# Synchronisation of the shared PSUM banks in the final chunk of a hand-scheduled CIN and MLP tower kernel

A Trainium2 kernel in raw Bass, reviewed for correctness before it was run.

## The reference

~~~python
import numpy as np
import jax
import jax.numpy as jnp
def _softmax(x, axis=-1):
    return jax.nn.softmax(x, axis=axis)
def _gelu(x):
    return jax.nn.gelu(x, approximate=True)
def _silu(x):
    return jax.nn.silu(x)
def _sigmoid(x):
    return jax.nn.sigmoid(x)
def _layernorm(x, axis=-1, eps=1e-05):
    m = jnp.mean(x, axis=axis, keepdims=True)
    v = jnp.var(x, axis=axis, keepdims=True)
    return (x - m) / jnp.sqrt(v + eps)
def _scatter_add(tgt, idx, src, axis=0):
    return tgt.at[idx].add(src)
def _segment_sum(src, seg, n):
    return jax.ops.segment_sum(src, seg, n)
kernel_name = 'mk_dlrm_tower_d1_rec_r8_ae8b43'
def setup_inputs(seed: int=0):
    np.random.seed(seed)
    _w = jnp.asarray
    def _rec_inputs():
        import jax
        import jax.numpy as jnp
        _tk = jax.random.key(seed)
        dense_ctx = jax.random.normal(jax.random.fold_in(_tk, 190), (512, 16), jnp.float32)
        ids = jnp.stack([jax.random.randint(jax.random.fold_in(_tk, 200 + f), (512,), 0, v, jnp.int32) for f, v in enumerate([12500, 12500, 1000, 1250, 1250, 1000, 1250, 125000, 125000, 1000, 125000, 125000, 1250, 125000, 1250, 1000, 1250, 12500, 1000, 12500, 125000, 1250, 1250, 12500, 1000, 1000, 12500, 1250, 12500, 125000, 125000, 12500, 125000, 125000, 1250, 12500, 12500, 1250, 1000])], axis=1)
        tbl_0 = 0.05 * jax.random.normal(jax.random.fold_in(_tk, 500 + 0), (12500, 16), jnp.float32)
        tbl_1 = 0.05 * jax.random.normal(jax.random.fold_in(_tk, 500 + 1), (12500, 16), jnp.float32)
        tbl_2 = 0.05 * jax.random.normal(jax.random.fold_in(_tk, 500 + 2), (1000, 16), jnp.float32)
        tbl_3 = 0.05 * jax.random.normal(jax.random.fold_in(_tk, 500 + 3), (1250, 16), jnp.float32)
        tbl_4 = 0.05 * jax.random.normal(jax.random.fold_in(_tk, 500 + 4), (1250, 16), jnp.float32)
        tbl_5 = 0.05 * jax.random.normal(jax.random.fold_in(_tk, 500 + 5), (1000, 16), jnp.float32)
        tbl_6 = 0.05 * jax.random.normal(jax.random.fold_in(_tk, 500 + 6), (1250, 16), jnp.float32)
        tbl_7 = 0.05 * jax.random.normal(jax.random.fold_in(_tk, 500 + 7), (125000, 16), jnp.float32)
        tbl_8 = 0.05 * jax.random.normal(jax.random.fold_in(_tk, 500 + 8), (125000, 16), jnp.float32)
        tbl_9 = 0.05 * jax.random.normal(jax.random.fold_in(_tk, 500 + 9), (1000, 16), jnp.float32)
        tbl_10 = 0.05 * jax.random.normal(jax.random.fold_in(_tk, 500 + 10), (125000, 16), jnp.float32)
        tbl_11 = 0.05 * jax.random.normal(jax.random.fold_in(_tk, 500 + 11), (125000, 16), jnp.float32)
        tbl_12 = 0.05 * jax.random.normal(jax.random.fold_in(_tk, 500 + 12), (1250, 16), jnp.float32)
        tbl_13 = 0.05 * jax.random.normal(jax.random.fold_in(_tk, 500 + 13), (125000, 16), jnp.float32)
        tbl_14 = 0.05 * jax.random.normal(jax.random.fold_in(_tk, 500 + 14), (1250, 16), jnp.float32)
        tbl_15 = 0.05 * jax.random.normal(jax.random.fold_in(_tk, 500 + 15), (1000, 16), jnp.float32)
        tbl_16 = 0.05 * jax.random.normal(jax.random.fold_in(_tk, 500 + 16), (1250, 16), jnp.float32)
        tbl_17 = 0.05 * jax.random.normal(jax.random.fold_in(_tk, 500 + 17), (12500, 16), jnp.float32)
        tbl_18 = 0.05 * jax.random.normal(jax.random.fold_in(_tk, 500 + 18), (1000, 16), jnp.float32)
        tbl_19 = 0.05 * jax.random.normal(jax.random.fold_in(_tk, 500 + 19), (12500, 16), jnp.float32)
        tbl_20 = 0.05 * jax.random.normal(jax.random.fold_in(_tk, 500 + 20), (125000, 16), jnp.float32)
        tbl_21 = 0.05 * jax.random.normal(jax.random.fold_in(_tk, 500 + 21), (1250, 16), jnp.float32)
        tbl_22 = 0.05 * jax.random.normal(jax.random.fold_in(_tk, 500 + 22), (1250, 16), jnp.float32)
        tbl_23 = 0.05 * jax.random.normal(jax.random.fold_in(_tk, 500 + 23), (12500, 16), jnp.float32)
        tbl_24 = 0.05 * jax.random.normal(jax.random.fold_in(_tk, 500 + 24), (1000, 16), jnp.float32)
        tbl_25 = 0.05 * jax.random.normal(jax.random.fold_in(_tk, 500 + 25), (1000, 16), jnp.float32)
        tbl_26 = 0.05 * jax.random.normal(jax.random.fold_in(_tk, 500 + 26), (12500, 16), jnp.float32)
        tbl_27 = 0.05 * jax.random.normal(jax.random.fold_in(_tk, 500 + 27), (1250, 16), jnp.float32)
        tbl_28 = 0.05 * jax.random.normal(jax.random.fold_in(_tk, 500 + 28), (12500, 16), jnp.float32)
        tbl_29 = 0.05 * jax.random.normal(jax.random.fold_in(_tk, 500 + 29), (125000, 16), jnp.float32)
        tbl_30 = 0.05 * jax.random.normal(jax.random.fold_in(_tk, 500 + 30), (125000, 16), jnp.float32)
        tbl_31 = 0.05 * jax.random.normal(jax.random.fold_in(_tk, 500 + 31), (12500, 16), jnp.float32)
        tbl_32 = 0.05 * jax.random.normal(jax.random.fold_in(_tk, 500 + 32), (125000, 16), jnp.float32)
        tbl_33 = 0.05 * jax.random.normal(jax.random.fold_in(_tk, 500 + 33), (125000, 16), jnp.float32)
        tbl_34 = 0.05 * jax.random.normal(jax.random.fold_in(_tk, 500 + 34), (1250, 16), jnp.float32)
        tbl_35 = 0.05 * jax.random.normal(jax.random.fold_in(_tk, 500 + 35), (12500, 16), jnp.float32)
        tbl_36 = 0.05 * jax.random.normal(jax.random.fold_in(_tk, 500 + 36), (12500, 16), jnp.float32)
        tbl_37 = 0.05 * jax.random.normal(jax.random.fold_in(_tk, 500 + 37), (1250, 16), jnp.float32)
        tbl_38 = 0.05 * jax.random.normal(jax.random.fold_in(_tk, 500 + 38), (1000, 16), jnp.float32)
        _rk = jax.random.fold_in(_tk, 7)
        W_top1 = 0.05 * jax.random.normal(jax.random.fold_in(_tk, 801), (400, 512), jnp.float32)
        W_top2 = 0.0441942 * jax.random.normal(jax.random.fold_in(_tk, 802), (512, 256), jnp.float32)
        W_top3 = 0.0625 * jax.random.normal(jax.random.fold_in(_tk, 803), (256, 1), jnp.float32)
        b_top1 = jnp.zeros((512,), jnp.float32)
        b_top2 = jnp.zeros((256,), jnp.float32)
        return (dense_ctx, ids, tbl_0, tbl_1, tbl_2, tbl_3, tbl_4, tbl_5, tbl_6, tbl_7, tbl_8, tbl_9, tbl_10, tbl_11, tbl_12, tbl_13, tbl_14, tbl_15, tbl_16, tbl_17, tbl_18, tbl_19, tbl_20, tbl_21, tbl_22, tbl_23, tbl_24, tbl_25, tbl_26, tbl_27, tbl_28, tbl_29, tbl_30, tbl_31, tbl_32, tbl_33, tbl_34, tbl_35, tbl_36, tbl_37, tbl_38, W_top1, b_top1, W_top2, b_top2, W_top3)
    dense_ctx, ids, tbl_0, tbl_1, tbl_2, tbl_3, tbl_4, tbl_5, tbl_6, tbl_7, tbl_8, tbl_9, tbl_10, tbl_11, tbl_12, tbl_13, tbl_14, tbl_15, tbl_16, tbl_17, tbl_18, tbl_19, tbl_20, tbl_21, tbl_22, tbl_23, tbl_24, tbl_25, tbl_26, tbl_27, tbl_28, tbl_29, tbl_30, tbl_31, tbl_32, tbl_33, tbl_34, tbl_35, tbl_36, tbl_37, tbl_38, W_top1, b_top1, W_top2, b_top2, W_top3 = _rec_inputs()
    def _L0_rec_setup():
        import jax, jax.numpy as jnp
        import numpy as np
        B, F0, D = (512, 39, 16)
        CIN = [128, 128, 128]
        def _cin_layer(X0, Xi, W, b):
            H = W.shape[0]
            F0_, Fi = (X0.shape[1], Xi.shape[1])
            Wr = W.reshape(H, F0_, Fi)
            return jnp.einsum('hjk,bjd,bkd->bhd', Wr, X0, Xi) + b[None, :, None]
        key = jax.random.key(seed)
        ks = jax.random.split(key, 4)
        x = jax.random.normal(ks[0], (B, F0, D), dtype=jnp.float32)
        fields = [F0] + CIN
        inp = {'embedded_features': x}
        for i in range(len(CIN)):
            cin = F0 * fields[i]
            cout = fields[i + 1]
            kw = jax.random.fold_in(ks[1], i)
            inp[f'W{i}'] = jax.random.normal(kw, (cout, cin), dtype=jnp.float32) / np.sqrt(cin)
            inp[f'b{i}'] = jnp.zeros((cout,), dtype=jnp.float32)
        return inp
    _L0_rec_all = _L0_rec_setup()
    _L0_rec_in = {k: v for k, v in _L0_rec_all.items() if k in ('W0', 'b0', 'W1', 'b1', 'W2', 'b2')}
    del _L0_rec_all
    return {'dense_ctx': dense_ctx, 'ids': ids, 'tbl_0': tbl_0, 'tbl_1': tbl_1, 'tbl_2': tbl_2, 'tbl_3': tbl_3, 'tbl_4': tbl_4, 'tbl_5': tbl_5, 'tbl_6': tbl_6, 'tbl_7': tbl_7, 'tbl_8': tbl_8, 'tbl_9': tbl_9, 'tbl_10': tbl_10, 'tbl_11': tbl_11, 'tbl_12': tbl_12, 'tbl_13': tbl_13, 'tbl_14': tbl_14, 'tbl_15': tbl_15, 'tbl_16': tbl_16, 'tbl_17': tbl_17, 'tbl_18': tbl_18, 'tbl_19': tbl_19, 'tbl_20': tbl_20, 'tbl_21': tbl_21, 'tbl_22': tbl_22, 'tbl_23': tbl_23, 'tbl_24': tbl_24, 'tbl_25': tbl_25, 'tbl_26': tbl_26, 'tbl_27': tbl_27, 'tbl_28': tbl_28, 'tbl_29': tbl_29, 'tbl_30': tbl_30, 'tbl_31': tbl_31, 'tbl_32': tbl_32, 'tbl_33': tbl_33, 'tbl_34': tbl_34, 'tbl_35': tbl_35, 'tbl_36': tbl_36, 'tbl_37': tbl_37, 'tbl_38': tbl_38, 'W_top1': W_top1, 'b_top1': b_top1, 'W_top2': W_top2, 'b_top2': b_top2, 'W_top3': W_top3, 'L0_rec_W0': _L0_rec_in['W0'], 'L0_rec_b0': _L0_rec_in['b0'], 'L0_rec_W1': _L0_rec_in['W1'], 'L0_rec_b1': _L0_rec_in['b1'], 'L0_rec_W2': _L0_rec_in['W2'], 'L0_rec_b2': _L0_rec_in['b2']}
def reference(dense_ctx, ids, tbl_0, tbl_1, tbl_2, tbl_3, tbl_4, tbl_5, tbl_6, tbl_7, tbl_8, tbl_9, tbl_10, tbl_11, tbl_12, tbl_13, tbl_14, tbl_15, tbl_16, tbl_17, tbl_18, tbl_19, tbl_20, tbl_21, tbl_22, tbl_23, tbl_24, tbl_25, tbl_26, tbl_27, tbl_28, tbl_29, tbl_30, tbl_31, tbl_32, tbl_33, tbl_34, tbl_35, tbl_36, tbl_37, tbl_38, W_top1, b_top1, W_top2, b_top2, W_top3, L0_rec_W0, L0_rec_b0, L0_rec_W1, L0_rec_b1, L0_rec_W2, L0_rec_b2):
    import jax
    import jax.numpy as jnp
    def _L0_rec_ref(embedded_features, W0, b0, W1, b1, W2, b2):
        import jax, jax.numpy as jnp
        import numpy as np
        B, F0, D = (512, 39, 16)
        CIN = [128, 128, 128]
        def _cin_layer(X0, Xi, W, b):
            H = W.shape[0]
            F0_, Fi = (X0.shape[1], Xi.shape[1])
            Wr = W.reshape(H, F0_, Fi)
            return jnp.einsum('hjk,bjd,bkd->bhd', Wr, X0, Xi) + b[None, :, None]
        X0 = embedded_features
        Ws = [(W0, b0), (W1, b1), (W2, b2)]
        Xi = X0
        res = []
        for W, b in Ws:
            Xi = _cin_layer(X0, Xi, W, b)
            res.append(Xi.sum(axis=2))
        return jnp.concatenate(res, axis=1)
    e = jnp.stack([tbl_0[ids[:, 0]], tbl_1[ids[:, 1]], tbl_2[ids[:, 2]], tbl_3[ids[:, 3]], tbl_4[ids[:, 4]], tbl_5[ids[:, 5]], tbl_6[ids[:, 6]], tbl_7[ids[:, 7]], tbl_8[ids[:, 8]], tbl_9[ids[:, 9]], tbl_10[ids[:, 10]], tbl_11[ids[:, 11]], tbl_12[ids[:, 12]], tbl_13[ids[:, 13]], tbl_14[ids[:, 14]], tbl_15[ids[:, 15]], tbl_16[ids[:, 16]], tbl_17[ids[:, 17]], tbl_18[ids[:, 18]], tbl_19[ids[:, 19]], tbl_20[ids[:, 20]], tbl_21[ids[:, 21]], tbl_22[ids[:, 22]], tbl_23[ids[:, 23]], tbl_24[ids[:, 24]], tbl_25[ids[:, 25]], tbl_26[ids[:, 26]], tbl_27[ids[:, 27]], tbl_28[ids[:, 28]], tbl_29[ids[:, 29]], tbl_30[ids[:, 30]], tbl_31[ids[:, 31]], tbl_32[ids[:, 32]], tbl_33[ids[:, 33]], tbl_34[ids[:, 34]], tbl_35[ids[:, 35]], tbl_36[ids[:, 36]], tbl_37[ids[:, 37]], tbl_38[ids[:, 38]]], axis=1)
    z = _L0_rec_ref(e, L0_rec_W0, L0_rec_b0, L0_rec_W1, L0_rec_b1, L0_rec_W2, L0_rec_b2)
    z = z.reshape(z.shape[0], -1)
    h = jnp.concatenate([z, dense_ctx], axis=1)
    h = jnp.maximum(h @ W_top1 + b_top1, 0.0)
    h = jnp.maximum(h @ W_top2 + b_top2, 0.0)
    y = h @ W_top3
    return y
_drawn_inputs = setup_inputs
def setup_inputs(seed=0):
    import zlib
    import numpy as np
    out = dict(_drawn_inputs(seed))
    spreads = {'b_top1': (0.0, 0.1),
     'b_top2': (0.0, 0.1),
     'L0_rec_b0': (0.0, 0.1),
     'L0_rec_b1': (0.0, 0.1),
     'L0_rec_b2': (0.0, 0.1)}
    factors = {'tbl_0': 8.0,
     'tbl_1': 6.075,
     'tbl_2': 5.1,
     'tbl_3': 6.831,
     'tbl_4': 8.0,
     'tbl_5': 8.0,
     'tbl_6': 8.0,
     'tbl_7': 6.927,
     'tbl_8': 8.0,
     'tbl_9': 8.0,
     'tbl_10': 8.0,
     'tbl_11': 6.592,
     'tbl_12': 8.0,
     'tbl_13': 8.0,
     'tbl_14': 4.221,
     'tbl_15': 5.579,
     'tbl_16': 8.0,
     'tbl_17': 8.0,
     'tbl_18': 8.0,
     'tbl_19': 6.178,
     'tbl_20': 7.348,
     'tbl_21': 8.0,
     'tbl_22': 8.0,
     'tbl_23': 8.0,
     'tbl_24': 8.0,
     'tbl_25': 7.241,
     'tbl_26': 5.867,
     'tbl_27': 8.0,
     'tbl_28': 8.0,
     'tbl_29': 8.0,
     'tbl_30': 6.525,
     'tbl_31': 6.621,
     'tbl_32': 8.0,
     'tbl_33': 7.391,
     'tbl_34': 8.0,
     'tbl_35': 6.407,
     'tbl_36': 7.873,
     'tbl_37': 6.567,
     'tbl_38': 8.0,
     'L0_rec_W0': 3.29}
    for name, (base, spread) in spreads.items():
        noise = np.random.default_rng([zlib.crc32(name.encode()), seed]).standard_normal(out[name].shape)
        drawn = base * np.exp(spread * noise) if base else spread * noise
        out[name] = jnp.asarray(drawn.astype(out[name].dtype))
    for name, factor in factors.items():
        out[name] = (out[name] * factor).astype(out[name].dtype)
    return out
~~~

## The kernel before

This version failed with a data race:

~~~text
PsumBankConflict: PSUM bank conflict (core 0): PE WRITE(quad_ps) and the earlier Activation READ(quad_ps) both use PSUM bank 0, partitions 0-31, and nothing orders them: the earlier instruction is Activation instruction #1655 and engine PE is only synchronized with Activation instructions through #1653. Two engines may not access one 2048-byte PSUM bank within the same 32-partition quadrant at the same time, reads included and whether or not their bytes overlap (here partitions 0-127 on Activation and 0-127 on PE): the bank is one single-ported RAM per partition and the hardware does not arbitrate. On trn2 the NEFF runs to completion and NRT reports TRAINIUM_NC_ERROR_TYPE_PSUM_COLLISION (NRT_EXEC_COMPLETED_WITH_ERR, code 1004), a colliding read can return corrupted data and a colliding Activation or DVE write is mostly dropped; measured for every pairing of a PE write, an Activation read or write and a DVE read or write in one block, clean across quadrants and across banks. Order the two with a semaphore wait, or put them on different banks. (neuron-cc's scheduler fences such pairs, in a pass concourse does not run; Tile serializes the accesses to each PSUM bank.)
Prior Instruction I-9157 : ACT TensorCopy out=[dt.float32@z_set+980:[[1536, 128], [8, 2], [1, 4]]] in=[dt.float32@quad_ps_set+39:[[512, 128], [40, 8]]]  update:S[g_stored]++1
[cut]
~~~

Parts that the change does not touch are left out, as marked.

~~~python
from contextlib import ExitStack
import numpy as np
import concourse.bass as bass
from concourse import mybir
F32 = mybir.dt.float32
F32R = mybir.dt.float32r
I32 = mybir.dt.int32
ALU = mybir.AluOpType
ACT = mybir.ActivationFunctionType
AX_X = mybir.AxisListType.X
VOCABS = [12500, 12500, 1000, 1250, 1250, 1000, 1250, 125000, 125000, 1000, 125000, 125000, 1250,
          125000, 1250, 1000, 1250, 12500, 1000, 12500, 125000, 1250, 1250, 12500, 1000, 1000, 12500,
          1250, 12500, 125000, 125000, 12500, 125000, 125000, 1250, 12500, 12500, 1250, 1000]
B, FIELDS, D, H = 512, 39, 16, 128
CTX = 16
N1, N2 = 512, 256
COLS = B * D
CW = 512
CHUNKS = COLS // CW
CB = CW // D
HALF_CHUNKS = CHUNKS // 2
HB = B // 2
BLK_B = 128 // D
BLKS = CW // 128
PAIRS = BLKS // 2
HALF_B = BLK_B // 2
SHIFTS = FIELDS // 2 + 1
SPT = 128 // FIELDS
PK = SPT * FIELDS
QT = -(-SHIFTS // SPT)
QT_LAST = (SPT - 1) * FIELDS
X_ROWS = FIELDS + SPT * QT - 1
DUP = X_ROWS - FIELDS
XC = X_ROWS * CW
GF = 512 // H
GROUPS = -(-FIELDS // GF)
D_GROUPS = (1, 4, 6, 9)
A_GROUPS = (0, 2, 3, 5, 7, 8)
ND, NA = len(D_GROUPS), len(A_GROUPS)
D_RING, A_RING = 2, 3
ADDS = 4
KEEP = NA - ADDS
PARTS_LEFT = 2 + KEEP * GF
PARTS = [(0, HALF_CHUNKS), (HALF_CHUNKS, CHUNKS - 4), (CHUNKS - 4, CHUNKS)]
PART_AT = {HALF_CHUNKS: 0, CHUNKS - 1: 1}
FPG = 128 // CB
GATHERS = -(-FIELDS // FPG)
HALF_G = GATHERS // 2
LAST_G = CB * (FIELDS - FPG * (GATHERS - 1))
# ... lines 50 to 54 left out
BUFS = 2
# ... lines 56 to 58 left out
TRANSPOSE_AT, STORE_XT_AT = (1, 3), (1, 2)
LAYER2_AT, STORE_Z3_AT = (1, 6), (1, 3)
G_AT, STORE_G_AT = (3, 3), {(3, 3): 0, (3, 4): 1}
LAST_G_AT, STORE_LAST_G_AT = (1, 0), {(1, 0): 1, (1, 1): 0}
REDUCE_AT, FIRST_REDUCE_AT = 1, 2
# ... lines 64 to 66 left out
PRODUCTS_AT = {(0, 3): (0,), (1, 0): (1,), (1, 2): (2,), (1, 3): (3,), (2, 0): (4, 5), (2, 2): (6,)}
LATE_PRODUCTS_AT = {(1, 0): (0,), (1, 2): (1, 2), (1, 3): (3,), (2, 0): (4,), (2, 2): (5,), (2, 3): (6,)}
FIRST_TILES = 4
ROWS_AT, LATE_ROWS_AT = (0, 5), (1, 0)
LATE = (1,)
FIRST_TRANSPOSE_AT, FIRST_STORE_XT_AT = {(0, 4): (1,), (1, 4): (2, 3)}, {(0, 2): (1,), (1, 2): (2, 3)}
FIRST_BATCHES = (1, 2, 4, 4)
FIRST_L0_AT, FIRST_HIGH_X1_AT = 5, 3
FIRST_G_AT, FIRST_STORE_G_AT = (3, 8), (3, 5)
SECOND_TRANSPOSE_AT, SECOND_STORE_XT_AT, SECOND_ROWS_AT = (2, 7), (2, 5), (2, 4)
SECOND_L0_AT = {(3, 1): 0, (3, 2): 1, (3, 3): 2, (3, 4): 3, (3, 5): 4, (3, 6): 5, (3, 7): 6}
SECOND_HIGH_X1_AT, FIRST_SUM_X1_AT = (3, 4), (2, 1)
FIRST_DIAG_AT = {(0, 1): 1, (1, 1): 2, (1, 3): 3}
FIRST_PRODUCTS_AT = {(0, 2): 2, (0, 3): 3}
SECOND_PRODUCTS_AT = {(2, 2): (0,), (2, 3): (1, 2), (3, 0): (3, 4), (3, 1): (5, 6)}
WARM_UP = 8
GATHER_AT = ((0, 1), (0, 3), (1, 1), (1, 2), (1, 3), (2, 1), (2, 3), (3, 1), (3, 2), (3, 3))
FIRST_GATHER_AT = 3 * ((0, 3),) + 3 * ((1, 3),) + 4 * ((2, 3),) + ((3, 0), (3, 1), (3, 2)) + 2 * ((3, 3),)
# ... lines 85 to 89 left out
D_FIELDS = [j for g in D_GROUPS for j in fields_of(g)]
D_ENDS = [sum(len(fields_of(g)) for g in D_GROUPS[:d + 1]) for d in range(ND)]
NDF = len(D_FIELDS)
# ... lines 93 to 101 left out
def build(nc, picks0, picks, tables, x_first, x_rows, w0a, w0b, w1, w2, biases, b1_row, ctx_in, wt1, wt1c, bt1, wt2, bt2, wt3,
          ident_in, mask_in, out):
    with ExitStack() as stack:
        def sb(name, shape, dt=F32):
            return stack.enter_context(nc.sbuf_tensor(name, shape, dt))
        def ps(name):
            return stack.enter_context(nc.psum_tensor(name, [128, 512], F32))
        def sem(name):
            return stack.enter_context(nc.semaphore(name))
# ... lines 111 to 181 left out
        x2t_ready = sem("x2t_ready")
        g_ready, g_stored = sem("g_ready"), sem("g_stored")
        z3_ready, z3_stored = sem("z3_ready"), sem("z3_stored")
        mlp_ready, mlp_stored = sem("mlp_ready"), sem("mlp_stored")
# ... lines 186 to 266 left out
        def _(sp):
# ... lines 268 to 320 left out
            def copy_diag(n, u, pair):
                transposed_now, taken_before = value(stored(n)), value(PAIRS * (n - 1) + pair + 1)
                sp.wait_ge(xt_ready, transposed_now)
                sp.wait_ge(g_ready, taken_before)
# ... lines 325 to 377 left out
        def _(dve):
# ... lines 379 to 434 left out
            def reduce_parts(n, i):
# ... lines 436 to 439 left out
                if not is_zero(n):
                    dve.wait_ge(g_ready, PAIRS * (n - 1) + i // 2 + 1)
                nc.vector.tensor_reduce(x2t[:, i, :], left[:, :, :], AX_X, ALU.add).then_inc(x2t_ready, 1)
            def first_body():
                for i in range(BLKS):
                    for d in range(ND):
                        add_group(0, 0, i, d)
                        if i < BLKS - 1 and d == 1:
                            low_first(i + 1)
                        if (i, d) in FIRST_DIAG_AT:
                            diag_first(FIRST_DIAG_AT[i, d])
                        if i > 0 and d == FIRST_REDUCE_AT:
                            reduce_parts(0, i - 1)
                        if (i, d) == FIRST_SUM_X1_AT:
                            sum_x1(0)
                        if (i, d) in FIRST_PRODUCTS_AT:
                            multiply_first(FIRST_PRODUCTS_AT[i, d])
                        for t in SECOND_PRODUCTS_AT.get((i, d), ()):
                            multiply_l0(1, t)
            def body(n, u, last=False):
                late = is_late(n)
                low_x1_at = (PART_LOW_X1_AT if isinstance(n, int) and n in PART_AT else
                             LATE_LOW_X1_AT if late else LOW_X1_AT)
                products_at = LATE_PRODUCTS_AT if late else PRODUCTS_AT
                for i in range(BLKS):
                    for d in range(ND):
                        add_group(n, u, i, d)
                        if d == (FIRST_REDUCE_AT if i == 0 and isinstance(n, int) and n == 1 else REDUCE_AT):
                            reduce_parts(n - (i == 0), (i - 1) % BLKS)
                        if (i, d) == SUM_X1_AT:
                            sum_x1(n)
                        if last and (i, d) == BIAS_Z1_AT:
                            dve.wait_ge(z1_summed, CHUNKS)
                            nc.vector.tensor_scalar(z[:, 0, :], z[:, 0, :], bias0d[:, :], None, ALU.add
                                                    ).then_inc(z1_biased, 1)
                        if (i, d) == low_x1_at and not last:
                            low_x1(n + 1, 1 - u)
                        if not last:
                            for t in products_at.get((i, d), ()):
                                multiply_l0(n + 1, t)
            def split_w1(part):
                j0, j1 = W1_PARTS[part], W1_PARTS[part + 1]
                dve.wait_ge(w1_hi_ready, part + 1)
                nc.vector.tensor_tensor(w1_lo[:, j0:j1, :], w1_sb[:, j0:j1, :], w1_hi[:, j0:j1, :].bitcast(F32),
                                        ALU.subtract).then_inc(w1_lo_ready, 1)
            nc.vector.memset(no_bias[:, :], 0.0)
            dve.wait_ge(small_loaded, 64)
            nc.vector.tensor_scalar(bias0d[:, :], bias_sb[:, 0:1], float(D), None, ALU.mult)
            nc.vector.tensor_scalar(bias2d[:, :], bias_sb[:, 2:3], float(D), None, ALU.mult
                                    ).then_inc(bias_ready, 1)
            dve.wait_ge(w0_loaded, 32)
            nc.vector.tensor_tensor(w0_sb[:, :, :], w0_sb[:, :, :], w0b_sb, ALU.add).then_inc(w0_ready, 1)
            split_w1(0)
            multiply_first(0)
            split_w1(1)
            low_first(0)
            multiply_first(1)
            split_w1(2)
            diag_first(0)
            first_body()
            low_x1(1, 1)
            body(1, 1)
            with dve.Fori(1, HALF_CHUNKS // 2) as h:
                for u in range(2):
                    body(2 * h + u, u)
            body(HALF_CHUNKS, 0)
            body(HALF_CHUNKS + 1, 1)
            with dve.Fori(HALF_CHUNKS // 2 + 1, CHUNKS // 2 - 1) as h:
                for u in range(2):
                    body(2 * h + u, u)
            body(CHUNKS - 2, 0)
            body(CHUNKS - 1, 1, last=True)
            reduce_parts(CHUNKS - 1, BLKS - 1)
        @block.tensor
        def _(pe):
            def layer0(m, t):
                pe.wait_ge(products_ready, QT * (m - 1) + t + 1)
                rows = PK if t < QT - 1 else QT_LAST
                nc.tensor.matmul(quad_ps[:, :], w0_sb[0:rows, t, :], products[0:rows, t, :],
                                 start=(t == 0), stop=(t == QT - 1)).then_inc(products_used, 1)
            def transpose(bank, i):
                return nc.tensor.transpose(bank[:, FIELDS * i:FIELDS * (i + 1)],
                                           rows3[0:FIELDS, 128 * i:128 * (i + 1)], ident[:, :])
            def transposes():
                for i in range(BLKS):
                    mm = transpose(xt_ps, i)
                mm.then_inc(transposed, 1)
            def layer0_first(i):
                pe.wait_ge(first_products, i + 1)
                cols = slice(128 * i, 128 * (i + 1))
                for t in range(QT):
                    rows = PK if t < QT - 1 else QT_LAST
                    mm = nc.tensor.matmul(quad_ps[:, cols], w0_sb[0:rows, t, :], products[0:rows, t, cols],
                                          start=(t == 0), stop=(t == QT - 1))
                mm.then_inc(first_summed, 1)
            def transpose_first(i):
                pe.wait_ge(first_loaded[i], 32 * SPT)
                if i in FIRST_BATCHES:
                    pe.wait_ge(first_diag, i)
                transpose(rows_ps, i).then_inc(transposed, 1)
            def layer1(n, u, i, g, transposing=False, starting=False, ending=False, g_of=None):
                q = BLKS * n + i
                fields = fields_of(g)
                if g in D_GROUPS:
                    d = D_GROUPS.index(g)
                    bank, filled = d_ps[d % D_RING], d_filled
                    if d >= D_RING:
                        pe.wait_ge(vector_added, NDF * q + D_ENDS[d - D_RING])
                    elif not is_zero(q):
                        pe.wait_ge(vector_added, NDF * (q - 1) + D_ENDS[ND - D_RING + d])
                else:
                    a = A_GROUPS.index(g)
                    bank, filled = a_ps[(NA * i + a) % A_RING], a_filled
                    if a >= A_RING or not is_zero(q):
                        pe.wait_ge(staged_ready, NA * q + a - A_RING + 1)
                def multiply(x, w, start=False, stop=False):
                    return nc.tensor.matmul(bank[:, 0:H * len(fields)], x[:, u, 128 * i:128 * (i + 1)],
                                            w[:, fields[0]:fields[-1] + 1, :].rearrange("p j h -> p (j h)"),
                                            start=start, stop=stop)
                if is_zero(q) and g in W1_PART_AT:
                    pe.wait_ge(w1_hi_ready, W1_PART_AT[g] + 1)
                multiply(x1_hi, w1_hi, start=True)
                if is_zero(q) and g in W1_PART_AT:
                    pe.wait_ge(w1_lo_ready, W1_PART_AT[g] + 1)
                elif g_of:
                    if is_zero(g_of[0]):
                        pe.wait_ge(first_diag, 2 * g_of[1] + 2)
                    else:
                        pe.wait_ge(diag_copied[g_of[1]], 16 * BLK_B * g_of[0])
                elif transposing:
                    pe.wait_ge(rows_loaded, 16 * SPT * (n + 1))
                elif starting:
                    pe.wait_ge(xt_ready, stored(n + 1))
                multiply(x1_hi, w1_lo)
                if g_of:
                    if not is_zero(PAIRS * g_of[0] + g_of[1]):
                        pe.wait_ge(g_stored, 2 * (PAIRS * g_of[0] + g_of[1]))
                elif transposing:
                    if is_zero(n):
                        pe.wait_ge(z1_summed, 1)
                    else:
                        pe.wait_ge(g_stored, 2 * PAIRS * n - 1)
                elif ending:
                    pe.wait_ge(x1_hi_ready, i + 2 if is_zero(n) and i < BLKS - 1 else stored(n + 1))
                elif is_zero(n) and g == 0:
                    pe.wait_ge(x1_lo_ready, i + 1)
                elif i == 0 and g == 0:
                    pe.wait_ge(x1_lo_ready, stored(n))
                multiply(x1_lo, w1_hi, stop=True).then_inc(filled, 1)
            def g_pair(n, pair):
                for i in (2 * pair, 2 * pair + 1):
                    for r in range(2):
                        rows = slice(64 * r, 64 * r + 64)
                        bank = g_ps if r == 0 else rows_ps if pair == 0 else quad_ps
                        at = HALF_B * (FIELDS + 1) * (i % 2)
                        if i == 2 * pair and r == 0:
                            pe.wait_ge(x2t_ready, BLKS * n + 2 * pair + 2)
                        elif i == 2 * pair and pair == 1 and not (isinstance(n, int) and n == CHUNKS - 1):
                            pe.wait_ge(z1_summed, n + 2)
                        mm = nc.tensor.matmul(bank[:, at:at + HALF_B * (FIELDS + 1)], x2t[rows, i, :],
                                              diag[rows, i, :, :].rearrange("p b j -> p (b j)"), start=True, stop=True)
                mm.then_inc(g_ready, 1)
            def layer2(part):
                c0, c1 = PARTS[part]
                base = 0 if c0 < HALF_CHUNKS else HB
                pe.wait_ge(g_stored, 2 * PAIRS * c1)
                if part == 0:
                    pe.wait_ge(late_loaded, 16 * (3 + W2_LOADS))
                else:
                    pe.wait_ge(z3_stored, part)
                for j in range(FIELDS):
                    mm = nc.tensor.matmul(z3_ps[:, 0:(c1 - c0) * CB], w2_sb[:, j, :],
                                          g_sb[:, j, c0 * CB - base:c1 * CB - base],
                                          start=(j == 0), stop=(j == FIELDS - 1))
                mm.then_inc(z3_ready, 1)
            def first_body():
                for i in range(BLKS):
                    for g in range(GROUPS):
                        transposing = (i, g) == SECOND_TRANSPOSE_AT
                        starting = SECOND_L0_AT.get((i, g)) == 0
                        ending = i < BLKS - 1 and g == GROUPS - 2
                        g_of = (0, 0) if (i, g) == FIRST_G_AT else None
                        layer1(0, 0, i, g, transposing, starting, ending, g_of)
                        if transposing:
                            transposes()
                        if (i, g) in SECOND_L0_AT:
                            layer0(1, SECOND_L0_AT[i, g])
                        for ahead in FIRST_TRANSPOSE_AT.get((i, g), ()):
                            transpose_first(ahead)
                        if i < BLKS - 1 and g == FIRST_L0_AT:
                            layer0_first(i + 1)
                        if g_of:
                            g_pair(*g_of)
            def body(n, u, last=False):
                part = PART_AT.get(n) if isinstance(n, int) else None
                late = is_late(n)
                l0_at = LATE_L0_AT if late else PART_L0_AT if part is not None else L0_AT
                for i in range(BLKS):
                    for g in range(GROUPS):
                        transposing = not last and (i, g) == TRANSPOSE_AT
                        starting = not last and l0_at.get((i, g)) == 0
                        ending = not last and (i, g) == (BLKS - 1, GROUPS - 2)
                        g_of = (n, 0) if (i, g) == G_AT else (n - 1, 1) if (i, g) == LAST_G_AT else None
                        if part is not None and (i, g) == LAYER2_AT:
                            if not last:
                                pe.wait_ge(xt_ready, stored(n + 1))
                            layer2(part)
                        layer1(n, u, i, g, transposing, starting, ending, g_of)
                        if transposing:
                            transposes()
                        if not last and (i, g) in l0_at:
                            if part is not None and l0_at[i, g] == 0:
                                pe.wait_ge(z3_stored, part + 1)
                            layer0(n + 1, l0_at[i, g])
                        if g_of:
                            g_pair(*g_of)
            pe.wait_ge(w1_loaded[0], 16)
            for _ in range(WARM_UP):
                nc.tensor.matmul(g_ps[:, :], w1_sb[:, 0, :], w1_sb[:, 0:GF, :], start=True, stop=True)
            pe.wait_ge(small_loaded, 64)
            transpose_first(0)
            pe.wait_ge(w0_ready, 1)
            layer0_first(0)
            pe.wait_ge(diag_set, 1)
            pe.wait_ge(x1_hi_ready, 1)
            first_body()
            pe.wait_ge(x1_hi_ready, stored(1))
            body(1, 1)
            with pe.Fori(1, HALF_CHUNKS // 2) as h:
                for u in range(2):
                    body(2 * h + u, u)
            body(HALF_CHUNKS, 0)
            body(HALF_CHUNKS + 1, 1)
            with pe.Fori(HALF_CHUNKS // 2 + 1, CHUNKS // 2 - 1) as h:
                for u in range(2):
                    body(2 * h + u, u)
            body(CHUNKS - 2, 0)
            body(CHUNKS - 1, 1, last=True)
            banks = [rows_ps, d_ps[0], d_ps[1], a_ps[0]]
            last_q = BLKS * CHUNKS - 1
            pe.wait_ge(mlp_loaded, 16 * 4)
            pe.wait_ge(z1_biased, 1)
            def mlp1(mt, rows):
                cols = slice(128 * mt, 128 * (mt + 1))
                return nc.tensor.matmul(banks[mt][:, :], wt1_sb[:, rows, cols], z[:, rows, :],
                                        start=False, stop=(rows == 2))
            for mt in range(N1 // 128):
                if mt == 1:
                    pe.wait_ge(vector_added, NDF * (last_q + 1))
                elif mt == 3:
                    pe.wait_ge(staged_ready, NA * (last_q + 1))
                nc.tensor.matmul(banks[mt][:, :], wt1c_sb[:, 128 * mt:128 * (mt + 1)], ctx_sb[:, :],
                                 start=True, stop=False)
                mlp1(mt, 0)
            pe.wait_ge(diag_copied[1], 16 * BLK_B * (CHUNKS - 1))
            pe.wait_ge(g_stored, 2 * (PAIRS * CHUNKS - 1))
            g_pair(CHUNKS - 1, 1)
            layer2(2)
            pe.wait_ge(g_stored, 2 * PAIRS * CHUNKS)
            for mt in range(N1 // 128):
                mlp1(mt, 1)
            pe.wait_ge(z3_stored, 3)
            for mt in range(N1 // 128):
                mlp1(mt, 2).then_inc(mlp_ready, 1)
            for mt in range(N2 // 128):
                for kt in range(N1 // 128):
                    if mt == 0:
                        pe.wait_ge(mlp_stored, kt + 1)
                    mm = nc.tensor.matmul(a_ps[1 + mt][:, :], wt2_sb[:, kt, 128 * mt:128 * (mt + 1)], h1[:, kt, :],
                                          start=(kt == 0), stop=(kt == N1 // 128 - 1))
                mm.then_inc(mlp_ready, 1)
            for kt in range(N2 // 128):
                pe.wait_ge(mlp_stored, N1 // 128 + kt + 1)
                mm = nc.tensor.matmul(g_ps[0:1, :], wt3_sb[:, kt:kt + 1], h2[:, kt, :],
                                      start=(kt == 0), stop=(kt == N2 // 128 - 1))
            mm.then_inc(mlp_ready, 1)
        @block.scalar
        def _(act):
            def high_x1(n, u):
                act.wait_ge(products_used, QT * n)
                nc.scalar.activation(x1_hi[:, u, :], quad_ps[:, :], ACT.Identity, bias=bias_sb[:, 0:1]
                                     ).then_inc(x1_hi_ready, 1)
            def high_first(i):
                act.wait_ge(first_summed, i + 1)
                cols = slice(128 * i, 128 * (i + 1))
                nc.scalar.activation(x1_hi[:, 0, cols], quad_ps[:, cols], ACT.Identity, bias=bias_sb[:, 0:1]
                                     ).then_inc(x1_hi_ready, 1)
            def store_xt_first(i):
                act.wait_ge(transposed, FIRST_BATCHES[i])
                nc.scalar.copy(xt[:, 0, i, :], rows_ps[:, FIELDS * i:FIELDS * (i + 1)]).then_inc(xt_ready, 1)
            def store_xt(n, u):
                act.wait_ge(transposed, stored(n))
                if not (isinstance(n, int) and n < 2):
                    act.wait_ge(vector_added, NDF * BLKS * (n - 1))
                    if isinstance(n, int) and n == 2:
                        act.wait_ge(first_diag, BLKS)
                    else:
                        act.wait_ge(diag_copied[0], 16 * BLK_B * (n - 2))
                        act.wait_ge(diag_copied[1], 16 * BLK_B * (n - 2))
                nc.scalar.copy(xt[:, u, :, :], xt_ps.rearrange("p (i j) -> p i j", j=FIELDS)).then_inc(xt_ready, 1)
            def store_rows(m):
                act.wait_ge(rows_loaded, 16 * SPT * m)
                if isinstance(m, int) and m == 1:
                    act.wait_ge(first_diag, BLKS)
                else:
                    act.wait_ge(products_ready, QT * (m - 1))
                nc.scalar.copy(rows_ps[0:PK, :], rows3[:, :]).then_inc(rows_ready, 1)
            def stage(n, u, i, a):
                q = BLKS * n + i
                act.wait_ge(a_filled, NA * q + a + 1)
                if a == 0:
                    if i == 0 and not is_zero(n):
                        act.wait_ge(xt_ready, stored(n))
                    if not (isinstance(q, int) and q < 2):
                        act.wait_ge(x2t_ready, q - 1)
                for at, j in enumerate(fields_of(A_GROUPS[a])):
                    last = nc.scalar.activation(parts[:, i % 2, 2 + GF * a + at, :],
                                                a_ps[(NA * i + a) % A_RING][:, H * at:H * (at + 1)],
                                                ACT.Copy, scale=xt[:, u, i, j:j + 1])
                last.then_inc(staged_ready, 1)
            def store_g(n, pair, r, half):
                col = n * CB + 2 * pair * BLK_B
                act.wait_ge(g_ready, PAIRS * n + pair + 1)
                bank = g_ps if r == 0 else rows_ps if pair == 0 else quad_ps
                g = bank[:, 0:2 * HALF_B * (FIELDS + 1)].rearrange("p (i b j) -> p j i b", i=2, b=HALF_B)
                to = g_sb[:, :, bass.ds(col - half * HB, 2 * BLK_B)].rearrange("p j (i r b) -> p j i r b", i=2, r=2)
                nc.scalar.copy(to[:, :, :, r, :], g[:, 0:FIELDS, :, :])
                z2 = z[:, 1, bass.ds(col, 2 * BLK_B)].rearrange("p (i r b) -> p i r b", i=2, r=2)
                nc.scalar.copy(z2[:, :, r, :], g[:, FIELDS, :, :]).then_inc(g_stored, 1)
            def store_z3(part):
                cols = slice(PARTS[part][0] * CB, PARTS[part][1] * CB)
                act.wait_ge(z3_ready, part + 1)
                nc.scalar.activation(z[:, 2, cols], z3_ps[:, 0:cols.stop - cols.start], ACT.Identity, bias=bias2d[:, :]
                                     ).then_inc(z3_stored, 1)
            def first_body():
                for i in range(BLKS):
                    for a in range(NA):
                        stage(0, 0, i, a)
                        for ahead in FIRST_STORE_XT_AT.get((i, a), ()):
                            store_xt_first(ahead)
                        if i < BLKS - 1 and a == FIRST_HIGH_X1_AT:
                            high_first(i + 1)
                        if (i, a) == SECOND_ROWS_AT:
                            store_rows(1)
                        if (i, a) == SECOND_STORE_XT_AT:
                            store_xt(1, 1)
                        if (i, a) == FIRST_STORE_G_AT:
                            act.wait_ge(w1_lo_ready, 3)
                            store_g(0, 0, 0, 0)
                            store_g(0, 0, 1, 0)
                        if (i, a) == SECOND_HIGH_X1_AT:
                            high_x1(1, 1)
            def body(n, u, half, last=False, half_before=None):
                part = PART_AT.get(n) if isinstance(n, int) else None
                late = is_late(n)
                high_x1_at = PART_HIGH_X1_AT if part is not None else LATE_HIGH_X1_AT if late else HIGH_X1_AT
                for i in range(BLKS):
                    for a in range(NA):
                        stage(n, u, i, a)
                        if (i, a) == (LATE_ROWS_AT if late else ROWS_AT) and not last:
                            store_rows(n + 1)
                        if part is not None and (i, a) == STORE_Z3_AT:
                            store_z3(part)
                        if (i, a) == STORE_XT_AT and not last:
                            store_xt(n + 1, 1 - u)
                        if (i, a) == high_x1_at and not last:
                            high_x1(n + 1, 1 - u)
                        if (i, a) in STORE_LAST_G_AT:
                            store_g(n - 1, 1, STORE_LAST_G_AT[i, a], half if half_before is None else half_before)
                        if (i, a) in STORE_G_AT:
                            store_g(n, 0, STORE_G_AT[i, a], half)
            def load_w1(part):
                j0, j1 = W1_PARTS[part], W1_PARTS[part + 1]
                nc.scalar.dma_start(w1_sb[:, j0:j1, :], w1[:, j0:j1, :]).then_inc(w1_loaded[part], 16)
            def split_w1(part):
                j0, j1 = W1_PARTS[part], W1_PARTS[part + 1]
                act.wait_ge(w1_loaded[part], 16)
                nc.scalar.copy(w1_hi[:, j0:j1, :], w1_sb[:, j0:j1, :]).then_inc(w1_hi_ready, 1)
            nc.scalar.dma_start(w0_sb[:, :, :], w0a).then_inc(w0_loaded, 16)
            nc.scalar.dma_start(w0b_sb, w0b).then_inc(w0_loaded, 16)
            load_w1(0)
            load_w1(1)
            act.wait_ge(small_loaded, 64)
            for i in range(BLKS):
                last = nc.scalar.copy(diag[:, i, :, FIELDS], mask[:, :])
            last.then_inc(diag_set, 1)
            split_w1(0)
            act.wait_ge(first_written[0], 48)
            for s in range(SPT):
                src = bass.AP(x_first.tensor, 0, [[128, FIELDS], [1, 128]])
                nc.scalar.dma_start(rows3[FIELDS * s:FIELDS * (s + 1), 0:128], src).then_inc(first_loaded[0], 16)
            split_w1(1)
            act.wait_ge(first_loaded[0], 32 * SPT)
            load_w1(2)
            store_xt_first(0)
            act.wait_ge(bias_ready, 1)
            high_first(0)
            split_w1(2)
            first_body()
            body(1, 1, 0)
            with act.Fori(1, HALF_CHUNKS // 2) as h:
                for u in range(2):
                    body(2 * h + u, u, 0)
            body(HALF_CHUNKS, 0, 1, half_before=0)
            body(HALF_CHUNKS + 1, 1, 1)
            with act.Fori(HALF_CHUNKS // 2 + 1, CHUNKS // 2 - 1) as h:
                for u in range(2):
# ... lines 847 to 863 left out
def kernel(**inputs):
# ... lines 865 to 906 left out
    aps = {n.removesuffix("_dram"): nc.dram_tensor(n, v.shape, mybir.dt.from_np(v.dtype), kind="ExternalInput").ap()
           for n, v in arrays.items()}
    aps["x_first"] = nc.dram_tensor("x_first", (BLKS, X_ROWS0 * 128), F32, kind="Internal").ap()
    aps["x_rows"] = nc.dram_tensor("x_rows", (CHUNKS, XC), F32, kind="Internal").ap()
    aps["out"] = nc.dram_tensor("out_dram", (1, B), F32, kind="ExternalOutput").ap()
# ... lines 912 to 915 left out
~~~

## The change

The kernel runs a three-layer CIN over 16 chunks and then an MLP, with hand-placed semaphores between the engines and PSUM banks that serve several stages in turn. In the last chunk there is no next chunk to transpose, so the wait on `xt_ready` that precedes `layer2` in an earlier chunk does not apply. The change adds the matching wait for that case: TensorE holds the second `layer2` part until ScalarE has copied the preceding chunk's G block out of `quad_ps`. This orders the reported read and write with one extra wait and leaves the schedule otherwise unchanged.

~~~diff
--- before.py
+++ after.py
@@ -642,8 +642,10 @@
                         g_of = (n, 0) if (i, g) == G_AT else (n - 1, 1) if (i, g) == LAST_G_AT else None
                         if part is not None and (i, g) == LAYER2_AT:
                             if not last:
                                 pe.wait_ge(xt_ready, stored(n + 1))
+                            else:
+                                pe.wait_ge(g_stored, 2 * PAIRS * n - 1)
                             layer2(part)
                         layer1(n, u, i, g, transposing, starting, ending, g_of)
                         if transposing:
                             transposes()
~~~

## The check

The check is the build for the chip, then a run in the instruction-level simulator with its race detector on. The run must end, and the outputs must be finite and agree with the reference within bounds. The ways it can end:

A. it passes
B. a data race: two accesses to the same memory (SBUF, PSUM or DRAM) that nothing orders, a PSUM bank conflict among them
C. a semaphore race: a wait that different increments can meet, or an increment or clear that is not ordered with a wait and can change what the wait sees
D. deadlock or hang: instructions wait on each other for ever, whether the build finds the cycle, the simulator stops, or the run times out
E. NaN or inf turns up in an output or on the way
F. wrong values: finite, but they differ from the reference by more than the check allows
G. a read of memory that was never written or still holds another tile's data, or an access out of bounds
H. the build refuses the kernel: no space, an operand or instruction that the hardware rules do not allow, or a check of the builder such as low-precision accumulation
I. the chip stops the program with an error

## The review, before the run

**The reported conflict.** `z_set+980` is 512 + 468, so `col` is 464 with r=1. That is `store_g(14, 1, 1)`, which runs in body 15 at ACT slot (1,0). The PE write is `layer2(1)` at (1,6); `z3_ps` evidently shares `quad_ps`. PE's newest ACT knowledge there comes from `layer1(15,.,1,5)`, which waits for `staged_ready` of stage (1,0). That matches "through #1653".

**The new wait.** PAIRS=2 and n=15, so the value is 2·2·15−1 = 59. `g_stored` is 58 after chunk 14 pair 0. `STORE_LAST_G_AT = {(1, 0): 1, (1, 1): 0}` stores r=1 first, so 59 is exactly the `quad_ps` copy. Only ScalarE increments it, in program order. The reported pair is closed.

**Deadlock.** `store_g(14,1,1)` needs `g_ready` 30, which PE gives after (1,0), and stage (1,0), which is already filled. ACT's `store_z3(1)` at (1,3) waits for `layer2(1)`, which now waits only for ACT (1,0). There is no cycle.

**Other `quad_ps` users in chunk 15.**
- DVE reads: `g_pair(14,1)` waited for `z1_summed` 16. Safe.
- `store_z3(1)` against `g_pair(15,1)`: the tail waits for `g_stored` 62, reached at ACT (3,4), after (1,3). Safe.
- `layer2(2)` waits for `g_stored` 64 and `z3_stored` 2. Safe.
- `layer2(1)` reads `g_sb` columns 0–127, while ACT writes columns 192 and up. Disjoint.

**Other tail banks.** `g_ps` is covered by `g_stored` 62. `d_ps` is covered by `vector_added` at mt=1, and `a_ps[0]` by `staged_ready` at mt=3. `a_ps[1]` and `a_ps[2]` follow `mlp_stored`.

**Least trusted: `rows_ps` in the tail.** `banks = [rows_ps, d_ps[0], d_ps[1], a_ps[0]]`, and mt=0 writes `rows_ps` with `start=True`. The waits before it are `mlp_loaded` and `z1_biased`. The wait `pe.wait_ge(g_stored, 2 * (PAIRS * CHUNKS - 1))` comes only after the whole mt loop.

The last use of `rows_ps` before that is `g_pair(15,0)`, which puts r=1 there at PE (3,3). `store_g(15,0,1)` reads it at ACT (3,4), taking `g_stored` from 61 to 62. No exception for the last chunk is visible in either function for pair 0.

What PE knows of ACT after (3,3), with q=63:
- (3,5), (3,7), (3,8): `staged_ready` 6·63+1, +2, +3, so at most stage (3,2).
- (3,4), (3,6), (3,9): only `vector_added`.
- `g_stored` was last awaited at 60, inside `layer1` at (3,3).

Stage (3,2) precedes the store at (3,4). `z1_biased` comes from DVE inside its last body. The visible DVE waits there lead back to PE (`d_filled`, `g_ready`) or to staging of earlier blocks. Reduction of block 2 in slot i=3 covers ACT at most through (2,5), and block 3 is reduced after the body. `mlp_loaded` counts weight loads, whose issue code is hidden; nothing suggests that it waits for a G store.

So PE's write and ACT's read of the same bank, all 128 partitions, have no visible order. The Trainium skill's "PSUM — Partial Sum Buffer" says two engines on one bank and quadrant collide without hardware arbitration, reads included. The old run stopped in body 15 at (1,6), before this tail executed, so its silence proves nothing. `g_stored` 62 before mt=0 would close it, or `rows_ps` taken later in the order, behind a wait that covers the store.

**Numerics, shapes and space.** The change adds one wait and no data path, so these are as before. A pass would require hidden SP or DVE code to order the tail.

A 0.21, B 0.72, C 0.01, D 0.02, E 0.01, F 0.02, G 0.005, H 0.003, I 0.002

Forecast: B.

## The result

The version failed with a data race.

~~~text
PsumBankConflict: PSUM bank conflict (core 0): Activation READ(rows_ps) and the earlier PE WRITE(rows_ps) both use PSUM bank 2, partitions 0-31, and nothing orders them: the earlier instruction is PE instruction #2328 and engine Activation is only synchronized with PE instructions through #2321. Two engines may not access one 2048-byte PSUM bank within the same 32-partition quadrant at the same time, reads included and whether or not their bytes overlap (here partitions 0-127 on PE and 0-127 on Activation): the bank is one single-ported RAM per partition and the hardware does not arbitrate. On trn2 the NEFF runs to completion and NRT reports TRAINIUM_NC_ERROR_TYPE_PSUM_COLLISION (NRT_EXEC_COMPLETED_WITH_ERR, code 1004), a colliding read can return corrupted data and a colliding Activation or DVE write is mostly dropped; measured for every pairing of a PE write, an Activation read or write and a DVE read or write in one block, clean across quadrants and across banks. Order the two with a semaphore wait, or put them on different banks. (neuron-cc's scheduler fences such pairs, in a pass concourse does not run; Tile serializes the accesses to each PSUM bank.)
Prior Instruction I-7111 :  PE Matmult wait:S[z1_biased]>=1 out=[dt.float32@rows_ps_set:[[512, 128], [1, 512]]] in=[dt.float32@shifted_set+3072:[[3584, 16], [1, 512]], dt.float32@shifted_set+2560:[[3584, 16], [1, 128]]] start_tensor_calc=True stop_tensor_calc=False tile_size=(32, 128) tile_position=(0, 0) 
Current Instruction I-9250 : ACT TensorCopy wait:S[g_ready]>=31 out=[dt.float32@g_sb_set+228:[[9984, 128], [256, 39], [8, 2], [1, 4]]] in=[dt.float32@rows_ps_set:[[512, 128], [1, 39], [40, 8]]] 
~~~

## The repair

A later version passed the same check. Against the failing version:

~~~diff
--- before.py
+++ after.py
@@ -680,27 +680,28 @@
             banks = [rows_ps, d_ps[0], d_ps[1], a_ps[0]]
             last_q = BLKS * CHUNKS - 1
             pe.wait_ge(mlp_loaded, 16 * 4)
             pe.wait_ge(z1_biased, 1)
             def mlp1(mt, rows):
                 cols = slice(128 * mt, 128 * (mt + 1))
                 return nc.tensor.matmul(banks[mt][:, :], wt1_sb[:, rows, cols], z[:, rows, :],
                                         start=False, stop=(rows == 2))
             for mt in range(N1 // 128):
-                if mt == 1:
+                if mt == 0:
+                    pe.wait_ge(g_stored, 2 * (PAIRS * CHUNKS - 1))
+                elif mt == 1:
                     pe.wait_ge(vector_added, NDF * (last_q + 1))
                 elif mt == 3:
                     pe.wait_ge(staged_ready, NA * (last_q + 1))
                 nc.tensor.matmul(banks[mt][:, :], wt1c_sb[:, 128 * mt:128 * (mt + 1)], ctx_sb[:, :],
                                  start=True, stop=False)
                 mlp1(mt, 0)
             pe.wait_ge(diag_copied[1], 16 * BLK_B * (CHUNKS - 1))
-            pe.wait_ge(g_stored, 2 * (PAIRS * CHUNKS - 1))
             g_pair(CHUNKS - 1, 1)
             layer2(2)
             pe.wait_ge(g_stored, 2 * PAIRS * CHUNKS)
             for mt in range(N1 // 128):
                 mlp1(mt, 1)
             pe.wait_ge(z3_stored, 3)
             for mt in range(N1 // 128):
                 mlp1(mt, 2).then_inc(mlp_ready, 1)
             for mt in range(N2 // 128):
~~~

## Which parts matter

Each of these was run through the same check:

- only the part of the repair at lines 689 to 689 (from `if mt == 1:`) of the failing version: passed the check
- only the part of the repair at lines 697 to 697 (from `pe.wait_ge(g_stored, 2 * (PAIRS * CHUNKS - 1))`) of the failing version: failed with a data race, as before

## Why

**The fault.** The end of the PE program takes `rows_ps` as the first MLP accumulator (`banks = [rows_ps, d_ps[0], d_ps[1], a_ps[0]]`). It writes that bank at `mt` = 0 with only two waits after the last chunk's body, `pe.wait_ge(mlp_loaded, 16 * 4)` and `pe.wait_ge(z1_biased, 1)`. Neither orders the write with ScalarE's last read of G from the bank. The wait that would do so, `pe.wait_ge(g_stored, 2 * (PAIRS * CHUNKS - 1))`, stands after the whole `mt` loop, and PE's matmuls run in program order.

**The two instructions.** The ACT copy waits for `g_ready` >= 31. In `store_g` the wait is `PAIRS * n + pair + 1`, so 31 is n = 15, pair = 0. There `col` is 480; less `HB` = 256 it is 224, and r = 1 adds 4. That gives the printed `g_sb` offset 228, so the copy is `store_g(15, 0, 1)`, which ACT issues at (3,4). The PE matmul carries the `z1_biased` wait and `start_tensor_calc=True`, and contracts over 16 partitions. It is the `wt1c_sb` by `ctx_sb` matmul at `mt` = 0.

**Why nothing orders them.** `g_pair(15, 0)` fills `rows_ps` at PE (3,3). PE then runs groups 4 to 9.
- Its last ACT wait is at group 8, for `staged_ready` 6·63+3 = 381, which is stage (3,2). The store comes two stages later.
- ACT's latest knowledge of PE before the store comes from stage (3,4), which waits for group 7.
- Groups 8 and 9 are three matmuls each. If #2321 is group 7's last matmul, and each matmul counts one and waits none, they are #2322 to #2327. The tail's first matmul is then #2328, as printed.

PE can therefore enter the tail while the G block is still in the bank. In the reported order the write came before the read. The matmul writes all 512 columns, and the copy takes its data from the first 320, so the copy would find MLP partial sums there, as well as risk a collision.

**Why only here.** Inside the chunk bodies, the next PE write of `rows_ps` is the next chunk's `g_pair(n, 0)`. The `layer1` before it waits for `g_stored` 2·PAIRS·n, which covers every G store of the chunk before. The tail breaks that pattern.

**The change under review** is not the cause. Its wait for 59 closed the earlier `quad_ps` conflict in the same chunk. The tail was already written this way; the earlier run stopped before reaching it.

**The repair.** The added branch `if mt == 0:` with the `g_stored` wait for 62 removes the race. ACT gives 61 after the r = 0 store at (3,3) and 62 after the r = 1 store at (3,4), on the last copy that reads G from `rows_ps`. This is a real order, not a silenced check. It makes no cycle: in PE's code, group 7 and `g_pair(15, 0)`, the last things the store needs from PE, both precede the new wait.

The runs of parts decide it: the edit at line 689 alone passed, and deleting the wait at line 697 alone failed as before. The deletion is tidying. Once 62 has been awaited before `mt` = 0, the later wait holds already.

**Not settled.** The run does not show what values a run carried to the end would have given. How PE and ACT would be timed against each other on a chip is also not shown.

## On a chip

Yes, if the two engines meet as they did in the simulator: the `start=True` matmul overwrites G before it is copied (the code's `g_sb` and `z` columns for batch items 484–487 and 492–495), or a read in flight collides with the write. The Trainium skill's "PSUM — Partial Sum Buffer" says such a collision is not arbitrated, returns wrong data to the reader and ends the run with status 1004. No chip run is shown, and whether the timing there would bring them together is not known.

## The review in hindsight

The review was right in letter and place. The deciding step was to leave the edited line and list the previous user of each bank that the tail takes over. For `rows_ps` it found that the `g_stored` wait "comes only after the whole mt loop", and counted that PE's last `staged_ready` wait reaches "at most stage (3,2)" while the store sits at (3,4). It also saw that the earlier run's silence about the tail proved nothing, since that run stopped sooner. The fix it named, `g_stored` 62 before mt=0, is the part that passed alone.

One thing it left unsaid: from the missing order between "PE's write and ACT's read" it drew only a collision. PE knows of ACT at most through stage (3,2), so nothing keeps PE's `start=True` write from landing before the read and destroying the G block as well. The message reports that order.

## What to carry to other kernels

When a race is repaired with one added wait, the detector has said nothing about code after the point where the run stopped. Go through the rest of the program for the same kind of handover. Where a program's end reuses PSUM banks, list for each bank the last access of every other engine and find the wait that covers it before the first write; a correct wait placed a few lines after the write does not protect that write. Count what the new writer knows of the old reader when it writes: where that falls short and their bytes overlap, an overwrite before the read is as open as a collision.
